# A change to a kernel

A Trainium2 kernel in raw Bass. Each change is traced through the code before it is run; then its result is given, and at the end why.

## The inputs

The reference program's inputs, by name, type and shape:

~~~text
x: float32 [625, 768]
src: int32 [10000]
dst: int32 [10000]
edge_type_34: int32 [10000]
edge_type_8: int32 [10000]
L0_gnn_W1: float32 [8, 768, 768]
L0_gnn_root1: float32 [768, 768]
L0_gnn_b1: float32 [768]
L0_gnn_W2: float32 [8, 768, 768]
L0_gnn_root2: float32 [768, 768]
L0_gnn_b2: float32 [768]
L1_gnn_W_rel: float32 [34, 768, 768]
L1_gnn_W_root: float32 [768, 768]
L1_gnn_b_rgcn: float32 [768]
L1_gnn_W_gcn: float32 [768, 768]
L1_gnn_b_gcn: float32 [768]
L2_gnn_W1: float32 [768, 768]
L2_gnn_a_src1: float32 [8, 96]
L2_gnn_a_dst1: float32 [8, 96]
L2_gnn_b1: float32 [768]
L2_gnn_W2: float32 [768, 768]
L2_gnn_a_src2: float32 [1, 768]
L2_gnn_a_dst2: float32 [1, 768]
L2_gnn_b2: float32 [768]
L3_gnn_W: float32 [64, 64]
L3_gnn_attn_l: float32 [1, 12, 64]
L3_gnn_attn_r: float32 [1, 12, 64]
L3_gnn_W_res: float32 [64, 64]
~~~

## The kernel

This version passes the check below. Parts that the changes do not touch are left out, as marked.

~~~python
from contextlib import ExitStack
import concourse.bass as bass
from concourse import mybir
ALU = mybir.AluOpType
ACT = mybir.ActivationFunctionType
AX = mybir.AxisListType
F32 = mybir.dt.float32
F32R = mybir.dt.float32r
F16 = mybir.dt.float16
I32 = mybir.dt.int32
P = 128
N, D, E = 625, 768, 10000
NG = -(-N // P)
NP = NG * P
# ... lines 15 to 17 left out
EP, EC = 125, 80
# ... lines 19 to 21 left out
H3, C3 = 12, 64
# ... lines 23 to 33 left out
def gnn_kernel(nc, a, out):
    ctx = ExitStack()
    with ctx:
# ... lines 37 to 46 left out
        R = sb("R", [P, NG, 780])
# ... lines 48 to 55 left out
        alT = arena[0:H3, 7680:8320]
# ... lines 57 to 66 left out
        RC = 10
# ... lines 68 to 114 left out
        ntl = edge([P, NG, EC])
# ... lines 116 to 120 left out
        iota128 = edge([P, EC])
# ... lines 122 to 131 left out
        oh_s = sb("oh_s", [P, 2, NP], F16)
# ... lines 133 to 142 left out
        ident = sb("ident", [P, P])
        iota = sb("iota", [P, P + 2])
        iota16 = sb("iota16", [P, NP + 1], F16)
# ... lines 146 to 153 left out
        al = sb("al", [P, 3, NG, H3])
# ... lines 155 to 162 left out
        ps = ctx.enter_context(nc.psum_tensor("ps", [P, 8, 512], F32))
        psf = ps[:].rearrange("p b n -> p (b n)")
        U = nc.dram_tensor("U", [R1 * NP, D], F32, kind="Internal").ap()
        UMAIN = R1 * TO * P
        urow_d = nc.dram_tensor("urow_d", [R1 * NP, 1], F32, kind="Internal").ap()
        h_d = nc.dram_tensor("h_d", [NP, D], F32, kind="Internal").ap()
        kinv_d = nc.dram_tensor("kinv_d", [NP, R0 + R1], F32, kind="Internal").ap()
        rows_d = nc.dram_tensor("rows_d", [3, H3, NP], F32, kind="Internal").ap()
        terms_d = nc.dram_tensor("terms_d", [3, H3, 2, NP], F32, kind="Internal").ap()
        S = {n: sem(n) for n in (
            "x_in edges_in dve_nop w64_in consts vec_ok ln_var ln_std ln_h hT_tp hT_hi hT_lo "
            "w_hi w_lo steps evac pool_idx pool_nop msg_hi msg_lo agg_pe acc_out "
# ... lines 175 to 178 left out
            "elu_v elu_m elu_e bd_z bd_tp bd_ok ft_mm ft_ev chain out_st").split()}
# ... lines 180 to 184 left out
        v_st = [sem(f"v_st{j}") for j in range(2)]
        k_in = [sem("k_in0"), sem("k_in1")]
        g_in = [sem(f"g_in{b}") for b in range(GB)]
# ... lines 188 to 193 stand in the diff
        Q_GCN = Q_L1 + 2 * (R1 + 1)
        Q_G1, Q_G2 = Q_GCN + 2, Q_GCN + 4
        Q_END = Q_G2 + 2
# ... lines 197 to 205 left out
        def lists_at(k, j=None, i=None):
            if i is None:
                return [r for n in range(5) for r in lists_at(k, None, 5 * j + n)]
            return [R1 // 2 * k + r for r in sides_at(R1 // 2, i)]
        ZR = 288
        ZN = 2 * 2 * (R0 - 1)
        assert ZN * ZR >= UMAIN - R0 * NP
        def each_further(eng, n_ov, steps):
            with eng.Fori(0, NV // NVB) as b:
                with eng.If(b * NVB < n_ov):
                    with eng.Fori(0, NVB) as i:
                        with eng.If(b * NVB + i < n_ov):
                            steps(b * NVB + i)
        def sums(c0, g=None):
            if g is None:
                return ps[:, 0:NG, :] if c0 == 0 else psf[:, 512 * NG:512 * NG + 256 * NG].rearrange("p (g n) -> p g n", g=NG)
            return psf[:, ds(512 * g, 512)] if c0 == 0 else psf[:, ds(512 * NG + 256 * g, 256)]
        @block.sync
        def _(sp):
# ... lines 225 to 227 left out
            for k, name in enumerate(("src", "dst", "edge_type_8", "edge_type_34")):
                sp.dma_start(e_i[:, k, :], a[name].rearrange("(p c) -> p c", c=EC)).then_inc(S["edges_in"], 16)
            for k, name in enumerate(("L3_gnn_W", "L3_gnn_W_res")):
                for i in range(2):
                    sp.dma_start(w64[:, k, 64 * i:64 * i + 64], a[name]).then_inc(S["w64_in"], 16)
            def load(it, o, src):
                sp.wait_ge(S["w_lo"], o + 2 * it + 1)
                sp.dma_start(raw[:, o % 2], src).then_inc(w_in[o % 2], 16)
# ... lines 236 to 239 left out
            def store(it, o, r, hf):
                for g in range(NG):
                    sp.wait_ge(S["evac"], 5 * (o + 2 * it) + g + 3)
                    sp.dma_start(U[ds(r * NP + g * P, P), hf * HALF:(hf + 1) * HALF], ust[:, g, :]).then_inc(u_st[g], 16)
            def phase(Wr, root, o, nr, after):
                def pair(it):
                    for j in range(2):
                        load(it, o + 2 + j, rel(Wr, it + 1, j))
                        store(it, o + j, it, j)
                        f = 2 * it + j + (0 if o == Q_C1 else ZN // 2)
                        sp.dma_start(U[ds(f * ZR + R0 * NP, ZR), :].rearrange("r (c n) -> (r c) n", n=256).rearrange("(t p) n -> p t n", p=96),
                                     z16[0:96].bitcast(F32).unsqueeze(1).to_broadcast([96, ZR * D // 256 // 96, 256])
                                     ).then_inc(S["u_zero"], 16)
                lo = 0
                if o == Q_C1:
                    with sp.Fori(0, 5) as it:
                        pair(it)
# ... lines 257 to 259 left out
                if o == Q_C2:
                    with sp.Fori(0, NT // 18 + 1) as it:
                        pair(it)
                    sp.wait_ge(S["key_ok"], 1)
                    sp.dma_start(urow_d.rearrange("(r n) o -> r (n o)", n=NP), urow).then_inc(S["urow_st"], 16)
                    lo = NT // 18 + 1
                with sp.Fori(lo, nr - 1) as it:
# ... lines 267 to 272 left out
            def vector(name, v):
                if v >= 2:
                    sp.wait_ge(S["vec_ok"], v - 1)
                src = a[name]
                if len(src.shape) == 2:
                    src = src.rearrange("h c -> (h c)")
                elif len(src.shape) == 3:
                    src = src.rearrange("o h c -> (o h c)")
                sp.dma_start(vec[:, v % 2, :], src.partition_broadcast(P)).then_inc(v_in[v % 2], 16)
# ... lines 282 to 322 left out
            def attention(n, v, bias):
                H, s = HEADS[n][0], A[n]
                sp.wait_ge(s["row_cp"], 1)
                sp.dma_start(rows_d[n, 0:H, :], alT[0:H, :]).then_inc(s["row_st"], 16)
# ... lines 327 to 331 left out
                def head(it, j, more):
                    hd = 2 * it + j
                    sp.wait_ge(s["row_cp"], hd + 2)
# ... lines 335 to 367 left out
        def _(pool):
            pool.memset(x[:, NG - 1, :], 0.0).then_inc(S["consts"], 1)
            pool.memset(ident[:], 0.0).then_inc(S["consts"], 1)
# ... lines 371 to 385 left out
            pool.iota(iota16[:], [[1, NP + 1]], base=0, channel_multiplier=0, allow_small_or_imprecise_dtypes=True).then_inc(S["consts"], 1)
            pool.iota(iota128[:], [[P, EC]], base=0, channel_multiplier=0, allow_small_or_imprecise_dtypes=True).then_inc(S["consts"], 1)
# ... lines 388 to 472 left out
            def q_tiles(n):
                H, s = HEADS[n][0], A[n]
# ... lines 475 to 491 left out
        def _(act):
            cp, rl = ACT.Copy, ACT.Relu
            def split(it, o):
                act.wait_ge(w_in[o % 2], 16 * (it + o // 2 + 1))
                act.wait_ge(S["steps"], 5 * (o + 2 * it) + 5)
                act.activation(w_hi[:, o % 2], raw[:, o % 2], cp).then_inc(S["w_hi"], 1)
            def evac(it, o, g, dst, stored):
                s = 5 * (o + 2 * it) + g
                act.wait_ge(S["steps"], s + 11)
                if stored is not None:
                    act.wait_ge(u_st[g], stored)
                act.activation(dst, ps[:, (o + g) % 2, 0:HALF] if len(dst.shape) == 2 else
                               ps[:, (o + g) % 2, 0:HALF].rearrange("p (h c) -> p h c", h=dst.shape[1]), cp).then_inc(S["evac"], 1)
# ... lines 505 to 507 left out
            def transpose(k, fn):
                for kt in range(KT):
                    act.wait_ge(S["hT_tp"], KT * k + kt + 1)
                    b = 2 * (kt % 2)
                    act.activation(hT_hi[:, kt, :], psf[:, 512 * b:512 * b + NP], fn).then_inc(S["hT_hi"], 1)
            def phase(o, nr, st):
                def pair(it, first=False):
                    for j in range(2):
                        split(it, o + j + 1)
                        for g in range(NG):
                            evac(it, o + j, g, ust[:, g, :], None if first and j == 0 else 16 * (st + 2 * it + j))
# ... lines 519 to 531 left out
            def relations(o, st):
# ... lines 533 to 538 left out
                def pair(it, last):
                    for rr in range(2):
                        for j in range(2):
                            end = last and rr == 1
                            if not (end and j == 1):
                                act.wait_ge(w_in[1 - j], 16 * (2 * it + rr + j + Q_REL // 2 + 1))
                                act.wait_ge(S["steps"], S_REL + 4 * TC * it + TC * (2 * rr + j) + 10)
                                act.activation(w_hi[:, 1 - j], raw[:, 1 - j], cp).then_inc(S["w_hi"], 1)
                            for g in range(TC):
                                k = TC * (2 * rr + j) + g
                                act.wait_ge(S["steps"], S_REL + 4 * TC * it + k + 11)
                                act.wait_ge(u_st[TC * j + g], 16 * (2 * it + rr + st))
                                act.activation(ust[:, TC * j + g, :], ps[:, g, 0:HALF], cp).then_inc(S["evac"], 1)
                                if TC * j + g < 3 and not end:
                                    hc_part(it + rr, 1 - rr, TC * j + g)
# ... lines 554 to 562 left out
            def further():
# ... lines 564 to 567 left out
                def tile(c):
                    r = act.value_load(ov[0:1, 0, ds(c, 1)], min_val=0, max_val=R1 - 1)
                    k = act.value_load(ov[0:1, 1, ds(c, 1)], min_val=0, max_val=TO - 1)
                    for j in range(2):
                        act.wait_ge(vw_in[j], 16 * c + 16)
                        act.activation(w_hi[:, j], raw[:, j], cp).then_inc(S["v_hi"], 1)
# ... lines 574 to 576 left out
                    for j in range(2):
                        act.wait_ge(S["v_mm"], 2 * c + j + 1)
                        act.wait_ge(v_st[j], 16 * c + 16)
                        act.activation(ust[:, j, :], ps[:, j, 0:HALF], cp).then_inc(S["v_ev"], 1)
# ... lines 581 to 584 left out
                split(0, Q_GCN)
            def messages(ph):
                with act.Fori(0, NT // GU) as it:
                    for o in range(GU):
# ... lines 589 to 591 left out
                        act.activation(msg_hi[:, o % MB, :], gat[:, o % GB, :], cp,
# ... lines 593 to 598 left out
            split(0, 0)
# ... lines 600 to 611 left out
            for s in range(NG):
                act.wait_ge(S["ct_tp"], s + 1)
                b = 4 + 2 * (s % 2)
                act.activation(CT[:, s, :], psf[:, 512 * b:512 * b + NP], cp).then_inc(S["ct_cp"], 1)
            act.wait_ge(S["deg_ok"], 1)
            act.activation(std[:], deg[:], ACT.Sqrt).then_inc(S["deg_sq"], 1)
            transpose(3, cp)
            def dense(q, dst):
                for k in range(2):
                    if q + k + 1 < Q_SPLIT[q]:
                        split(0, q + k + 1)
# ... lines 623 to 627 left out
            act.wait_ge(S["ln_c"], 1)
            act.activation(CT, CT, ACT.Ln).then_inc(S["ln_cc"], 1)
            dense(Q_G1, lambda g, k: R[:, g, 0:H2 * (C2 + 1)].rearrange("p (h c) -> p h c", c=C2 + 1)[:, 4 * k:4 * k + 4, 0:C2])
# ... lines 631 to 637 stand in the diff
                if not (isinstance(it, int) and it == 0):
                    act.wait_ge(s["row_st"], 16 * hd)
                act.wait_ge(s["row_tp"], hd + 2)
                act.activation(hrow[:, j, :], ps[0:2 * NG, 2 + j, 0:P], cp).then_inc(s["row_cp"], 1)
# ... lines 642 to 649 stand in the diff
                        act.wait_ge(s[f"rd{j % 2}"], 16 * (it + j // 2) + 16)
                    act.wait_ge(s["p_ok"], 10 * it + i + 6)
                    act.activation(zt[:, t, :], rowZ[:, j % 2, :], ACT.Identity,
                                   bias=al[:, 0, t, ds(2 * it + j, 1)]).then_inc(s["z_ok"], 1)
                def e(it, i):
# ... lines 655 to 657 left out
                    if t in ADD_DVE:
                        act.wait_ge(s["d_ok"], len(by_dve) * (2 * it + j) + by_dve.index(t) + 1)
                    else:
                        act.wait_ge(s["q_ok"], len(by_pool) * (2 * it + j) + by_pool.index(t) + 1)
                    if H > 1:
                        act.wait_ge(s["o_mm"], 10 * it + i + 1)
                    act.activation(out_tile(i % 2, i % NG), zt[:, i % NG, :], ACT.Exp).then_inc(s["p_ok"], 1)
                def heads(it, m, last):
                    for i in range(m):
# ... lines 667 to 669 left out
                        if i % NG == 3 and not last:
                            head_rows(n, it + 1, i // NG)
                for i in range(3):
                    z(0, i)
                if H == 1:
                    heads(0, NG, True)
                else:
                    with act.Fori(0, H // 2 - 1) as it:
# ... lines 678 to 683 stand in the diff
            split(0, Q_G2)
# ... lines 685 to 703 stand in the diff
            n_chain = [0]
            def link(ins):
# ... lines 706 to 722 left out
            def transpose(k, relu):
                for kt in range(KT):
                    dve.wait_ge(S["hT_hi"], KT * k + kt + 1)
                    b = 2 * (kt % 2)
                    src, hi = psf[:, 512 * b:512 * b + NP], hT_hi[:, kt, :].bitcast(F32)
                    if relu:
                        dve.scalar_tensor_tensor(hT_lo[:, kt, :], src, 0.0, hi, ALU.max, ALU.subtract).then_inc(S["hT_lo"], 1)
                    else:
                        dve.tensor_tensor(hT_lo[:, kt, :], src, hi, ALU.subtract).then_inc(S["hT_lo"], 1)
            def split(it, o):
                dve.wait_ge(S["w_hi"], o + 2 * it + 1)
                dve.tensor_tensor(w_lo[:, o % 2], raw[:, o % 2], w_hi[:, o % 2].bitcast(F32), ALU.subtract).then_inc(S["w_lo"], 1)
            def sort(between):
# ... lines 736 to 744 left out
                dve.tensor_copy(rs[:], pre[:, :, EC - 1]).then_inc(S["srt_rs"], 1)
# ... lines 746 to 764 left out
                link(dve.tensor_scalar(pos_i[:], pos[:], -1.0, None, ALU.add))
                link(dve.tensor_single_scalar(hi_i[:], pos_i[:], 7, ALU.arith_shift_right))
                link(dve.tensor_copy(hi_f[:], hi_i[:]))
# ... lines 768 to 775 stand in the diff
                        dve.wait_ge(S["srt_mm"], s - 1)
                    dve.tensor_tensor(oh_lo[0:EP, b], lo_f[:, c0:c0 + RC].unsqueeze(2).to_broadcast([EP, RC, P]),
                                      iota[0:EP, 1:P + 1].unsqueeze(1).to_broadcast([EP, RC, P]), ALU.is_equal)
                    link(dve.tensor_tensor(oh_hi[0:EP], hi_f[:, c0:c0 + RC].unsqueeze(2).to_broadcast([EP, RC, NT]),
                                           iota[0:EP, 0:NT].unsqueeze(1).to_broadcast([EP, RC, NT]), ALU.is_equal))
                    dve.tensor_tensor(val_hi[0:EP, b], oh_hi[0:EP].unsqueeze(2).to_broadcast([EP, RC, 4, NT]),
                                      vals[:, c0:c0 + RC, :].unsqueeze(3).to_broadcast([EP, RC, 4, NT]), ALU.mult).then_inc(S["srt_rhs"], 1)
                dve.wait_ge(S["srt_mm"], EC // RC)
# ... lines 784 to 786 left out
                for k in range(2):
                    ins = dve.scalar_tensor_tensor(ix_f[:, k, :], tab[:, 2 + k, :], float(NP), tab[:, 0, :], ALU.mult, ALU.add)
# ... lines 789 to 794 left out
                link(ins)
                link(dve.tensor_reduce(grp_f[:, 0:NT // GB], grp_p[:], AX.X, ALU.add))
# ... lines 797 to 805 stand in the diff
                ins.then_inc(S["cnt_oh"], 1)
            def counted():
# ... lines 808 to 818 left out
            def c_side(part):
                def side(it, stride, o):
# ... lines 821 to 825 left out
                    n = NP if part == 0 else CW
                    dve.tensor_scalar(oh_s[:, o % 2, 0:n], iota16[:, 1 + CW * part:1 + CW * part + n], tab[:, 0, ds(t, 1)],
                                      None, ALU.is_equal).then_inc(S["c_oh"], 1)
                return side
            def messages(ph):
                with dve.Fori(0, NT // GU) as it:
# ... lines 832 to 839 left out
            def sources():
                dve.wait_ge(S["c_pe"], NT + 2)
                dve.tensor_scalar(has[:, 0:512], ps[0:R1, 7, :], 1.0, None, ALU.min)
                link(dve.tensor_scalar(has[:, 512:NP], ps[0:R1, 2, CW:CW + NP - 512], 1.0, None, ALU.min))
                link(dve.tensor_tensor_scan(rank, has, has, 0.0, ALU.add, ALU.max))
                dve.tensor_tensor(key, rank, has, ALU.mult)
                link(dve.tensor_scalar(urow, rank, float(TC * P), ubase[0:R1, 1:2], ALU.is_gt, ALU.mult))
# ... lines 847 to 858 stand in the diff
                place, rel = ov_f[:, 2, 0:NV], ov_f[:, 3, 0:NV]
                link(dve.tensor_reduce(rel, ov_cmp, AX.X, ALU.add))
                link(dve.tensor_scalar(place, rel, float(R1), None, ALU.is_ge))
                link(dve.scalar_tensor_tensor(place, rel, 2.0 * R1, place, ALU.is_ge, ALU.add))
                link(dve.scalar_tensor_tensor(rel, place, -float(R1), rel, ALU.mult, ALU.add))
                dve.tensor_copy(ov[:, 0, 0:NV], rel)
                dve.tensor_copy(ov[:, 1, 0:NV], place)
                dve.tensor_copy(ov[:, 0, NV:NV + 1], ov_f[:, 1, TO * R1 - 1:TO * R1]).then_inc(S["ov_ok"], 1)
# ... lines 867 to 881 left out
            def relations(o, v, stride, side):
                split(0, o + 1)
                bias(o, v, 0)
                split(0, o + 2)
# ... lines 886 to 889 left out
                for t in range(LEAD):
                    side(0, stride, t)
                def pair(it, sides, last=False):
                    for rr in range(2):
                        for j in range(2):
                            end = last and rr == 1
                            if not (end and j == 1):
                                dve.wait_ge(S["w_hi"], Q_REL + 4 * it + 2 * rr + j + 2)
                                dve.tensor_tensor(w_lo[:, 1 - j], raw[:, 1 - j], w_hi[:, 1 - j].bitcast(F32), ALU.subtract).then_inc(S["w_lo"], 1)
                            for g in range(TC):
                                if TC * j + g < 3 and not end:
                                    hc_part(it + rr, 1 - rr, TC * j + g)
                                if sides:
                                    for t in sides_at(stride, TC * (2 * rr + j) + g, 4 * TC):
                                        if not (isinstance(it, int) and stride * it + t + LEAD >= NT):
                                            side(it, stride, t + LEAD)
                lo = (NT - LEAD) // stride
                with dve.Fori(0, lo) as it:
                    pair(it, True)
                pair(lo, True)
                with dve.Fori(lo + 1, R1 // 2 - 1) as it:
                    pair(it, False)
                pair(R1 // 2 - 1, False, True)
                counts_out(1)
            def further():
# ... lines 915 to 931 left out
                split(0, Q_GCN)
            def phase(o, nr, v, stride=0, side=None):
                def ahead(it, t):
                    if not (isinstance(it, int) and stride * it + t + LEAD >= NT):
                        side(it, stride, t + LEAD)
                def pair(it, sides):
                    for j in range(2):
                        split(it, o + j + 1)
                        if sides:
                            for i in range(5 * j, 5 * j + 5):
                                for t in sides_at(stride, i):
                                    ahead(it, t)
                lo = 0
                if side:
                    for t in range(LEAD):
                        side(0, stride, t)
                    lo = (NT - LEAD) // stride
                    with dve.Fori(0, lo) as it:
                        pair(it, True)
                    pair(lo, True)
                    lo += 1
# ... lines 953 to 963 stand in the diff
                    dve.tensor_copy(lidx[:], ps[:, 7, 0:TC * R1]).then_inc(S["l_ix"], 1)
# ... lines 965 to 973 stand in the diff
                    with dve.Fori(5, lo) as it:
                        for j in range(2):
                            split(it, o + j + 1)
# ... lines 977 to 980 left out
                    dve.wait_ge(S["w_done"], NT // GB + 2)
                if lo < nr:
# ... lines 983 to 988 stand in the diff
                dve.wait_ge(S["vec_ok"], v + 1)
            def counts_out(part):
                dve.wait_ge(S["c_pe"], NT * (part + 1) + 2)
                dve.tensor_copy(C[:, :, CW * part:CW * (part + 1)], ps[:, 2:2 + NG, 0:CW]).then_inc(S["acc_out"], 1)
            def sums_out(ph, into_x):
                dve.wait_ge(S["agg_pe"], NT * (ph + 1) + MB)
                for c0, c1 in ((0, 512), (512, D)):
                    ins = dve.tensor_tensor((R if into_x else h)[:, :, c0:c1], R[:, :, c0:c1], sums(c0), ALU.add)
                if into_x:
                    link(ins)
                    ins = dve.tensor_tensor(x[:], x[:], R[:, :, 0:D], ALU.add)
# ... lines 1000 to 1008 left out
            split(0, 0)
# ... lines 1010 to 1043 left out
            for k in range(2):
                if Q_GCN + k + 1 < Q_SPLIT[Q_GCN]:
                    split(0, Q_GCN + k + 1)
            dve.wait_ge(v_in[1], 32)
            dve.tensor_tensor(x[:], x[:], vec[:, 1, :].unsqueeze(1).to_broadcast([P, NG, D]), ALU.add).then_inc(S["vec_ok"], 1)
            dve.wait_ge(S["vec_ok"], 4)
            dve.wait_ge(S["evac"], 5 * (Q_GCN + 2) + 2)
            for g in range(NG):
                dve.tensor_scalar(R[:, g, 0:D], R[:, g, 0:D], dinv[:, g:g + 1], None, ALU.mult).then_inc(S["gcn_y"], 1)
# ... lines 1053 to 1065 left out
            dve.tensor_tensor(CT, CT, h[:, :, 0:NP], ALU.add).then_inc(S["ct_ln"], 1)
            def heads_of(n, g):
                H, c = HEADS[n]
                return R[:, g, 0:H * (c + 1)].rearrange("p (h c) -> p h c", c=c + 1) if H > 1 else R[:, g, 0:c].unsqueeze(1)
            def scores(n, v, parts):
                H, c = HEADS[n]
                for k in range(2):
                    dve.wait_ge(v_in[(v + k) % 2], 16 * ((v + k) // 2 + 1))
                for g, h0, h1, done, value in parts:
                    dve.wait_ge(done, value)
                    t = [arena[:, 2560 + 1280 * k:2560 + 1280 * k + (h1 - h0) * c].rearrange("p (h c) -> p h c", c=c) for k in range(2)]
                    for k in range(2):
                        ins = dve.tensor_tensor(t[k], heads_of(n, g)[:, h0:h1, 0:c],
                                                vec[:, (v + k) % 2, h0 * c:h1 * c].rearrange("p (h c) -> p h c", c=c), ALU.mult)
                    link(ins)
                    for k in range(2):
                        ins = dve.tensor_reduce(al[:, k, g, h0:h1], t[k], AX.X, ALU.add)
                    link(ins)
                dve.sem_inc(A[n]["al_ok"], 1)
                dve.sem_inc(S["vec_ok"], 2)
                link(dve.tensor_scalar(al[:, 2, :, 0:H], al[:, 0, :, 0:H], 0.2, None, ALU.mult))
# ... lines 1087 to 1127 left out
            def head_out(n, it, j, put, steps):
                H, c = HEADS[n]
                s = A[n]
                hd = 2 * it + j
                base = steps * hd
# ... lines 1133 to 1139 left out
            def all_heads(n, put, steps):
                H = HEADS[n][0]
                def pair(it, first, last):
                    for i in range(2 * NG):
                        leaky(n, it, i)
                        if i % NG < 3 and not last:
                            maximum(n, it + 1, i // NG, ((0, 1), (2, 3), (4,))[i % NG])
                        if i == 3 and not first:
                            head_out(n, it - 1, 1, put, steps)
                        if i == NG + 3:
                            head_out(n, it, 0, put, steps)
                for j in range(2):
                    maximum(n, 0, j, range(NG))
                pair(0, True, False)
                with dve.Fori(1, H // 2 - 1) as it:
                    pair(it, False, False)
                pair(H // 2 - 1, False, True)
                head_out(n, H // 2 - 1, 1, put, steps)
# ... lines 1158 to 1161 left out
            scores(0, 4, [(g, H2 // 2 * k, H2 // 2 * (k + 1), S["evac"], 5 * (Q_G1 + k) + g + 3) for k in range(2) for g in range(NG)])
# ... lines 1163 to 1165 left out
            link(dve.tensor_tensor(h[:], h[:], vec[:, 0, :].unsqueeze(1).to_broadcast([P, NG, D]), ALU.add))
            dve.sem_inc(S["vec_ok"], 1)
            dve.tensor_scalar(R[:, :, 0:D], h[:], 0.0, None, ALU.min).then_inc(S["elu_m"], 1)
# ... lines 1169 to 1171 left out
            dve.scalar_tensor_tensor(h[:], R[:, :, 0:D], -1.0, h[:], ALU.add, ALU.add).then_inc(S["elu_v"], 1)
            dve.wait_ge(S["elu_v"], 1)
            dve.memset(R[:, :, D:D + 1], 1.0).then_inc(S["bd_ok"], 1)
            split(0, Q_G2)
            transpose(5, False)
            split(0, Q_G2 + 1)
            dve.wait_ge(S["w_lo"], Q_G2 + 4)
            scores(1, 7, [(g, 0, 1, S["evac"], 5 * (Q_G2 + 1) + g + 3) for g in range(NG)])
# ... lines 1180 to 1183 left out
            link(dve.tensor_tensor(x[:], x[:], vec[:, 1, :].unsqueeze(1).to_broadcast([P, NG, D]), ALU.add))
# ... lines 1185 to 1192 left out
                    ins = dve.scalar_tensor_tensor(x[:, g, cols], ps[:, b + k, 0:HALF], rz[:, 0, g:g + 1], x[:, g, cols], ALU.mult, ALU.add)
                ins.then_inc(A[1]["o_ev"], 1)
            dve.wait_ge(A[1]["o_ev"], NG)
# ... lines 1196 to 1203 stand in the diff
                dve.tensor_tensor(t, o, r, ALU.mult).then_inc(s["o_r"], 1)
                dve.wait_ge(s["o_r"], base + 3)
                dve.tensor_tensor(t, t, h[:, :, cols], ALU.add).then_inc(s["o_r"], 1)
# ... lines 1207 to 1212 left out
        def _(pe):
            def transpose(k):
                for kt in range(KT):
                    b = 2 * (kt % 2)
                    if kt >= 2:
                        pe.wait_ge(S["hT_lo"], KT * k + kt - 1)
                    for g in range(NG):
                        ins = pe.transpose(psf[:, 512 * b + P * g:512 * b + P * (g + 1)], h[:, g, P * kt:P * (kt + 1)], ident[:])
                    ins.then_inc(S["hT_tp"], 1)
            def step(it, o, g):
                s = 5 * (o + 2 * it) + g
                if g == 0:
                    pe.wait_ge(S["w_lo"], o + 2 * it + 3)
                pe.wait_ge(S["evac"], s + 1)
                acc = ps[:, (o + g) % 2, 0:HALF]
                product(acc, (hT_hi, hT_lo), o % 2, slice(P * g, P * (g + 1))).then_inc(S["steps"], 1)
# ... lines 1229 to 1242 left out
            def c_side(part):
                def side(it, stride, o):
# ... lines 1245 to 1248 left out
                    if part == 0:
                        pe.matmul(ps[0:R1, 7, :], oh_rr[:, b, :], oh_s[:, b, 0:512], start=False, stop=True, skip_group_check=True)
                        pe.matmul(ps[0:R1, 2, CW:CW + NP - 512], oh_rr[:, b, :], oh_s[:, b, 512:NP], start=False, stop=True, skip_group_check=True)
                    pe.matmul(bank(g, CW), oh_d[:, b, :], oh_s[:, b, 0:CW], start=False, stop=True, skip_group_check=True).then_inc(S["c_pe"], 1)
                return side
            def messages(ph, q, i):
                pe.wait_ge(S["evac"], 5 * q + 2)
                clear(i, range(8))
                with pe.Fori(0, NT // GU) as it:
                    for o in range(GU):
# ... lines 1259 to 1261 left out
                        for part in (msg_hi, msg_lo):
                            for c0, c1 in ((0, 512), (512, D)):
# ... lines 1264 to 1266 left out
            def sort(beside):
                for s in range(EC // RC):
                    pe.wait_ge(S["srt_rhs"], s + 1)
                    for c in range(RC):
                        ins = pe.matmul(ps[:, 5, 0:4 * NT], oh_lo[0:EP, s % 2, c, :], val_hi[0:EP, s % 2, c].rearrange("p v n -> p (v n)"),
                                        start=(s + c == 0), stop=(s * RC + c == EC - 1))
                    ins.then_inc(S["srt_mm"], 1)
                    beside(s)
# ... lines 1275 to 1279 left out
            def phase(o, nr, stride=0, side=None):
                def pair(it, sides):
                    for j in range(2):
                        for g in range(NG):
                            step(it, o + j, g)
                            if sides:
                                for t in sides_at(stride, 5 * j + g):
                                    if not (isinstance(it, int) and stride * it + t >= NT):
                                        side(it, stride, t)
                lo = 0
                if side:
                    lo = NT // stride
                    with pe.Fori(0, lo) as it:
                        pair(it, True)
                    pair(lo, True)
                    pair(lo + 1, False)
                    lo += 2
                    keys()
                    for it in range(lo, nr):
                        for i in range(2 * NG):
                            step(it, o + i // NG, i % NG)
                            for r in lists_at(it - lo, None, i):
                                node_list(r, r % 2)
# ... lines 1303 to 1312 stand in the diff
                    with pe.Fori(0, 2) as it:
                        for i in range(2 * NG):
                            step(it, o + 6 + i // NG, i % NG)
# ... lines 1316 to 1319 left out
                if lo < nr:
                    with pe.Fori(lo, nr) as it:
                        pair(it, False)
                for j in range(2):
                    for g in range(NG):
                        step(0, o + 2 * nr + j, g)
            def keys():
                pe.wait_ge(S["key_ok"], 1)
                pe.wait_ge(S["acc_out"], 2)
                for g in range(NG):
                    pe.transpose(ps[:, 3, R1 * g:R1 * (g + 1)], key[:, P * g:P * (g + 1)], ident[0:R1, 0:R1])
                pe.transpose(ps[0:1, 3, R1 * NG:R1 * (NG + 1)], rank[:, NP - 1:NP], ident[0:R1, 0:R1]).then_inc(S["key_tp"], 1)
                pe.matmul(ps[:, 7, :], z16[:, 0:P], z16[:], start=True, stop=True)
# ... lines 1333 to 1339 left out
            def product(acc, part, j, kt_rows):
                n = 0
                for kt in range(KT):
                    hi, lo = (t[:, kt, kt_rows] for t in part)
                    for l, r in ((hi, w_hi), (hi, w_lo), (lo, w_hi)):
                        ins = pe.matmul(acc, l, r[:, j, kt, :], start=(n == 0), stop=(n == 3 * KT - 1))
                        n += 1
                return ins
            def relations(stride, side):
                def hc_part(it, j, i):
# ... lines 1350 to 1352 left out
                    for k in range(2):
                        kt = 2 * i + k
                        for g in range(TC):
                            ins = pe.transpose(ps[:, 7, P * (TC * k + g):P * (TC * k + g + 1)],
                                               src_rows[:, TC * j + g, P * kt:P * (kt + 1)], ident[:])
                    ins.then_inc(S["hc_tp"], 1)
                for j in range(2):
                    for g in range(NG):
                        step(0, Q_L1 + j, g)
# ... lines 1362 to 1364 left out
                def pair(it, sides, last=False):
                    for rr in range(2):
                        for j in range(2):
                            for g in range(TC):
                                k = TC * (2 * rr + j) + g
                                if g == 0:
                                    pe.wait_ge(S["w_lo"], Q_REL + 4 * it + 2 * rr + j + 3)
                                if j + g == 0:
                                    pe.wait_ge(S["hc_lo"], 6 * it + 3 * rr + 4)
                                pe.wait_ge(S["evac"], S_REL + 4 * TC * it + k + 1)
                                product(ps[:, g, 0:HALF], hc[rr], j, slice(P * g, P * (g + 1))).then_inc(S["steps"], 1)
                                if TC * j + g < 3 and not (last and rr == 1):
                                    hc_part(it + rr, 1 - rr, TC * j + g)
                                if sides:
                                    for t in sides_at(stride, k, 4 * TC):
                                        side(it, stride, t)
                lo = NT // stride
                with pe.Fori(0, lo) as it:
                    pair(it, True)
                with pe.Fori(lo, R1 // 2 - 1) as it:
# ... lines 1385 to 1387 left out
                pe.sem_inc(S["steps"], S_SKIP)
            def further():
                pe.wait_ge(S["evac"], 5 * Q_GCN + 2)
                n_ov = pe.value_load(ov[0:1, 0, NV:NV + 1], min_val=0, max_val=NV)
                def tile(c):
# ... lines 1393 to 1398 left out
                    for kt in range(KT):
                        ins = pe.transpose(ps[:, 2 + kt // 3, P * (kt % 3):P * (kt % 3 + 1)], h[:, 0, P * kt:P * (kt + 1)], ident[:])
                        if kt % 3 == 2:
# ... lines 1402 to 1410 left out
            pe.sem_inc(S["steps"], 10)
# ... lines 1412 to 1417 left out
            for k in range(2):
                ins = pe.transpose(ps[:, 4, 64 * k:64 * k + 64], w64[:, k, :], ident[0:64, 0:64])
# ... lines 1420 to 1441 left out
            for s in range(NG):
# ... lines 1443 to 1445 left out
                for g in range(NG):
                    ins = pe.transpose(psf[:, 512 * b + P * g:512 * b + P * (g + 1)], C[:, g, P * s:P * (s + 1)], ident[:])
# ... lines 1448 to 1450 left out
            for k in range(2):
                for g in range(NG):
                    step(0, Q_GCN + k, g)
            pe.wait_ge(S["gcn_y"], NG)
            pe.wait_ge(S["ct_cp"], NG)
            for i in range(2 * NG):
# ... lines 1457 to 1462 left out
                pe.matmul(acc, ident[:], R[:, j, cols], start=False, stop=True).then_inc(S["gcn_mm"], 1)
# ... lines 1464 to 1466 left out
            for k in range(2):
                for g in range(NG):
                    step(0, Q_G1 + k, g)
            def rows(n):
# ... lines 1471 to 1480 stand in the diff
                if not (isinstance(it, int) and it == 0):
                    pe.wait_ge(s["row_cp"], hd)
                pe.wait_ge(s["mx_ok"], hd + 1)
                pe.transpose(ps[0:2 * NG, 2 + j, 0:P], mcol[:, j].rearrange("p k g -> p (k g)"), ident[:]).then_inc(s["row_tp"], 1)
            def tiles_(n):
                H, c = HEADS[n]
# ... lines 1487 to 1500 left out
                with pe.Fori(0, H // 2 - 1) as it:
                    for j in range(2):
                        for t in range(NG):
                            one(it, j, t)
                            if t == 2:
                                head_rows(n, it + 1, j)
                for j in range(2):
                    for t in range(NG):
                        one(H // 2 - 1, j, t)
# ... lines 1510 to 1515 stand in the diff
            pe.wait_ge(S["hT_lo"], 6 * KT)
            for k in range(2):
# ... lines 1518 to 1523 stand in the diff
                if g >= 2:
                    pe.wait_ge(A[1]["o_ev"], g - 1)
                for k, (c0, c1) in enumerate(((0, HALF), (HALF, D + 1))):
# ... lines 1527 to 1530 left out
            pe.wait_ge(S["ln_h"], 4 * NG)
            transpose(6)
# ... lines 1533 to 1548 stand in the diff
    import concourse.bacc as _bacc
    from concourse import mybir as _mybir
    from concourse.bass_utils import run_bass_kernel_spmd as _run
# ... lines 1552 to 1557 left out
    out = nc.dram_tensor("out_x", (N, D), _mybir.dt.float32, kind="ExternalOutput").ap()
# ... lines 1559 to 1561 left out
~~~

## The check

Each version is built for the chip and then run in the instruction-level simulator with its race detector on. The run must end, and the outputs must be finite and agree with the reference within bounds. A version can fail by a data race, a semaphore race, a deadlock, NaN or inf, wrong values, a read of memory that it has not written, or a refusal by the build. The simulator fills memory that was never written with NaN and refuses most reads of bytes that still belong to an earlier tile. The race detector takes semaphore waits and drains, with what follows from them, as order. Queue order serves between TensorE's matmuls and transposes, except in the row-tile case below; on another engine it does not order a compute instruction's write after an earlier compute instruction's read, whatever the distance. It also counts as data races, when nothing orders them, two engines on one PSUM bank and 32-partition quadrant, reads included; two matmuls from different row tiles of one tiling mode into one bank and quadrant; and two Pool instructions in which different Q7 cores both read or both write the same 16 partitions, the cores being counted from each operand's start partition. A wait on an engine's compute instruction covers its earlier compute instructions. Most reads of SBUF or PSUM bytes last written under another tensor's name are refused, padding included.

## Change 1, to the kernel above

~~~diff
--- before.py
+++ after.py
@@ -188,6 +188,7 @@
         A = [{m: sem(f"{m}_{n}") for m in ("al_ok row_tp row_cp row_st rs0 rd0 rm0 mx mx_ok q_ok z_ok l_ok d_ok p_ok o_mm o_ev"
                                            + (" rs1 rd1 rm1 o_r" if n != 1 else "")).split()} for n in range(3)]
         ADD_DVE = ()
+        FT_BANK = (0, 4, 6)
         HEADS = ((H2, C2), (1, D), (H3, C3))
         Q_C1, Q_C2 = 0, 2 * (R0 + 1)
         Q_L1 = 2 * Q_C2
@@ -631,7 +632,7 @@
             def rows(n):
                 H, s = HEADS[n][0], A[n]
                 act.wait_ge(s["row_tp"], 1)
-                act.activation(alT[0:H, :], psf[0:H, 0:NP], cp).then_inc(s["row_cp"], 1)
+                act.activation(alT[0:H, :], psf[0:H, 1024:1024 + NP], cp).then_inc(s["row_cp"], 1)
             def head_rows(n, it, j):
                 s = A[n]
                 hd = 2 * it + j
@@ -642,8 +643,6 @@
             def tiles_(n, out_tile):
                 H, s = HEADS[n][0], A[n]
                 act.sem_inc(s["z_ok"], 10)
-                for j in range(min(H, 2)):
-                    head_rows(n, 0, j)
                 def z(it, i):
                     j, t = i // NG, i % NG
                     if t == 0:
@@ -678,6 +677,8 @@
                         heads(it, 2 * NG, False)
                     heads(H // 2 - 1, 2 * NG, True)
             rows(0)
+            for j in range(2):
+                head_rows(0, 0, j)
             tiles_(0, lambda b, t: pt[:, b, :])
             act.wait_ge(S["elu_m"], 1)
             act.activation(R[:, :, 0:D], R[:, :, 0:D], ACT.Exp).then_inc(S["elu_e"], 1)
@@ -685,19 +686,23 @@
             transpose(5, cp)
             dense(Q_G2, lambda g, k: R[:, g, k * HALF:(k + 1) * HALF])
             rows(1)
+            head_rows(1, 0, 0)
             tiles_(1, lambda b, t: h[:, t, 0:NP])
             ln(3)
             transpose(6, rl)
             for i in range(2 * NG):
-                g = i // 2
+                g = i % NG
                 act.wait_ge(S["ft_mm"], i + 1)
-                src = psf[:, 1024 * (i % 4):1024 * (i % 4) + D]
-                if i % 2 == 0:
+                src = psf[:, FT_BANK[i % 3] * 512:FT_BANK[i % 3] * 512 + D]
+                if i < NG:
                     act.activation(R[:, g, :].rearrange("p (h c) -> p h c", c=C3 + 1)[:, :, 0:C3],
                                    src.rearrange("p (h c) -> p h c", c=C3), cp).then_inc(S["ft_ev"], 1)
                 else:
                     act.activation(h[:, g, :], src, cp).then_inc(S["ft_ev"], 1)
-            rows(2)
+                if i == NG + 1:
+                    rows(2)
+                if i >= 2 * NG - 2:
+                    head_rows(2, 0, i - 2 * NG + 2)
             tiles_(2, lambda b, t: pt[:, b, :])
         @block.vector
         def _(dve):
@@ -768,8 +773,8 @@
                 link(dve.scalar_tensor_tensor(lo_f[:], hi_f[:], -float(P), pos[:], ALU.mult, ALU.add))
                 for s in range(EC // RC):
                     b, c0 = s % 2, s * RC
-                    if s in (1, 4):
-                        between(s // 4)
+                    if s in (1, 4, 6):
+                        between((1, 4, 6).index(s))
                     if s >= 1:
                         dve.wait_ge(S["srt_rhs"], s)
                     if s >= 2:
@@ -797,9 +802,10 @@
                 dve.tensor_copy(grp[:], grp_f[:, 0:NT // GB]).then_inc(S["srt_tab"], 1)
             def one_hot_dst(b, t):
                 return dve.tensor_scalar(oh_d[:, b, :], iota16[:, 1:P + 1], tab[:, 1, ds(t, 1)], None, ALU.is_equal)
-            def one_hots():
+            def one_hots(between):
                 dve.tensor_tensor(oh_all, iota[:, 1:P + 1].unsqueeze(1).to_broadcast([P, NT, P]),
                                   tab[:, 1, :].unsqueeze(2).to_broadcast([P, NT, P]), ALU.is_equal)
+                between()
                 for k, n, o in ((2, R0, 0), (3, R1, R0)):
                     ins = dve.tensor_tensor(oh_r[:, :, o:o + n], iota[:, 0:n].unsqueeze(1).to_broadcast([P, NT, n]),
                                             tab[:, k, :].unsqueeze(2).to_broadcast([P, NT, n]), ALU.is_equal)
@@ -847,12 +853,13 @@
                 link(dve.scalar_tensor_tensor(urow, rank, ubase[0:R1, 0:1], urow, ALU.add, ALU.add))
                 dve.sem_inc(S["key_ok"], 1)
                 counts_out(0)
-            def further_list():
+            def keys():
                 dve.wait_ge(S["key_tp"], 1)
                 dve.tensor_copy(keyT[:].rearrange("p t r -> p (t r)"), ps[:, 3, 0:NG * R1])
                 for k in range(TO):
                     ins = dve.tensor_scalar(ov_f[:, 0, R1 * k:R1 * (k + 1)], ps[0:1, 3, NG * R1:(NG + 1) * R1], float((TC + k) * P), None, ALU.is_gt)
                 link(ins)
+            def further_list():
                 link(dve.tensor_tensor_scan(ov_f[:, 1, :], ov_f[:, 0, :], ov_f[:, 0, :], 0.0, ALU.add, ALU.max))
                 link(dve.tensor_tensor(ov_cmp, ov_f[:, 1, :].unsqueeze(1).to_broadcast([1, NV, TO * R1]),
                                        iota[0:1, 0:NV].unsqueeze(2).to_broadcast([1, NV, TO * R1]), ALU.is_le))
@@ -953,11 +960,12 @@
                     sources()
                     pair(lo, False)
                     lo += 1
-                    further_list()
+                    keys()
                     for it in range(lo, nr):
                         for j in range(2):
-                            split(it, o + j + 1)
-                            for r in lists_at(it - lo, j):
+                            for n, r in enumerate(lists_at(it - lo, j)):
+                                if n == 2:
+                                    split(it, o + j + 1)
                                 list_one_hot(r, r % 2)
                     lo = nr
                     dve.wait_ge(S["l_pe"], R1 + 2)
@@ -965,9 +973,9 @@
                 if o == Q_C1:
                     split(0, o + 1)
                     sort(lambda k: split(0, o + 2 + k))
-                    one_hots()
-                    split(0, o + 4)
-                    with dve.Fori(2, 5) as it:
+                    one_hots(lambda: split(0, o + 5))
+                    split(0, o + 6)
+                    with dve.Fori(3, 5) as it:
                         pair(it, False)
                     counted()
                     lo = 5 + NT // GU // 2
@@ -983,6 +991,8 @@
                     with dve.Fori(lo, nr) as it:
                         pair(it, False)
                 split(0, o + 2 * nr + 1)
+                if side:
+                    further_list()
                 split(0, o + 2 * nr + 2)
                 bias(o + 2 * nr, v, 0)
                 bias(o + 2 * nr, v, 1).then_inc(S["vec_ok"], 1)
@@ -1196,8 +1206,7 @@
             dve.memset(R[:, :, :].rearrange("p g (h c) -> p g h c", c=C3 + 1)[:, :, :, C3:C3 + 1], 1.0).then_inc(S["bd_ok"], 1)
             ln(3)
             transpose(6, True)
-            scores(2, 10, [(g, 0, H3, S["ft_ev"], 2 * g + 1) for g in range(NG)])
-            dve.wait_ge(S["ft_ev"], 2 * NG)
+            scores(2, 10, [(g, 0, H3, S["ft_ev"], g + 1) for g in range(NG)])
             def residual(hd, o, r, s, base):
                 t = kinv[:]
                 cols = ds(hd * C3, C3)
@@ -1303,10 +1312,12 @@
                     lo = nr
                 if o == Q_C1:
                     pair(0, False)
-                    sort(lambda k: step(0, o + 2 + k // NG, k % NG))
-                    for k in range(EC // RC, 2 * NG):
-                        step(0, o + 2 + k // NG, k % NG)
-                    pair(2, False)
+                    def steps(k0, k1):
+                        for k in range(k0, k1):
+                            step(0, o + 2 + k // NG, k % NG)
+                    n = EC // RC
+                    sort(lambda k: steps(3 * k // 2, 3 * (k + 1) // 2))
+                    steps(3 * n // 2, 4 * NG)
                     pe.wait_ge(S["srt_tab"], 1)
                     pe.wait_ge(S["cnt_oh"], 1)
                     pe.matmul(ps[:, 6, :], z16[:, 0:P], z16[:], start=True, stop=True)
@@ -1471,10 +1482,8 @@
                 H, s = HEADS[n][0], A[n]
                 pe.wait_ge(s["al_ok"], 1)
                 for g in range(NG):
-                    ins = pe.transpose(psf[0:H, P * g:P * (g + 1)], al[:, 0, g, 0:H], ident[:])
+                    ins = pe.transpose(psf[0:H, 1024 + P * g:1024 + P * (g + 1)], al[:, 0, g, 0:H], ident[:])
                 ins.then_inc(s["row_tp"], 1)
-                for j in range(min(H, 2)):
-                    head_rows(n, 0, j)
             def head_rows(n, it, j):
                 s = A[n]
                 hd = 2 * it + j
@@ -1510,6 +1519,8 @@
             for n in range(3):
                 pe.sem_inc(A[n]["p_ok"], 10)
             rows(0)
+            for j in range(2):
+                head_rows(0, 0, j)
             tiles_(0)
             pe.wait_ge(S["elu_v"], 1)
             transpose(5)
@@ -1518,6 +1529,7 @@
                 for g in range(NG):
                     step(0, Q_G2 + k, g)
             rows(1)
+            head_rows(1, 0, 0)
             pe.wait_ge(A[1]["p_ok"], NG + 10)
             for g in range(NG):
                 b = 4 + 2 * (g % 2)
@@ -1533,16 +1545,20 @@
             pe.wait_ge(S["hT_lo"], 7 * KT)
             pe.wait_ge(S["bd_ok"], 1)
             for i in range(2 * NG):
-                g, k = i // 2, i % 2
-                if i >= 4:
-                    pe.wait_ge(S["ft_ev"], i - 3)
+                g, k = i % NG, i // NG
+                if i >= 3:
+                    pe.wait_ge(S["ft_ev"], i - 2)
                 for kt in range(KT):
-                    o = 1024 * (i % 4) + P * kt
+                    o = FT_BANK[i % 3] * 512 + P * kt
                     rows_ = slice(P * g, P * (g + 1))
                     for m, (l, r) in enumerate(((hT_hi, bd_hi), (hT_hi, bd_lo), (hT_lo, bd_hi))):
                         ins = pe.matmul(psf[:, o:o + P], l[:, kt, rows_], r[:, k, :], start=(m == 0), stop=(m == 2))
                 ins.then_inc(S["ft_mm"], 1)
-            rows(2)
+                if i == NG + 1:
+                    rows(2)
+                if i >= 2 * NG - 2:
+                    head_rows(2, 0, i - 2 * NG + 2)
+            pe.wait_ge(S["ft_ev"], 2 * NG)
             tiles_(2)
 def kernel(**inputs):
     import numpy as _np
~~~

### Trace

1. The hunks in order.
 - `FT_BANK = (0, 4, 6)`: a new tuple of PSUM bank numbers.
 - ACT `rows`: reads psf columns 1024:1664 (banks 2, 3), was 0:640.
 - ACT `tiles_`, `rows(0)`, `rows(1)`: the first `head_rows` calls move to the callers, ahead of `act.sem_inc(s["z_ok"], 10)`.
 - ACT ft loop: g-major becomes k-major, three bank pairs, with `rows(2)` and `head_rows(2, 0, .)` inside.
 - DVE `sort`: a third split at s = 6. `one_hots` takes a split in its middle.
 - DVE `further_list`: cut into `keys()` and the rest; list one-hots now surround the split; the rest moves behind `split(0, o + 2 * nr + 1)`.
 - DVE C1: the pair loop starts at 3.
 - DVE `scores(2)`: waits g + 1; the `ft_ev` 2·NG wait is gone.
 - PE C1: steps are spread at 3 per 2 sort passes.
 - PE `rows`, `head_rows`, ft loop: mirrors of ACT, plus a `ft_ev` wait before `tiles_(2)`.

2. DVE split counts in C1 (o = 0). Before sort come splits 0 and 1. `(1, 4, 6).index(s)` gives 0, 1, 2, so splits 2, 3, 4. `one_hots` gives 5, then `split(0, o + 6)`. `Fori(3, 5)` gives `split(it, o + j + 1)` = 7, 8, 9, 10. Each appears once.

3. PE step counts. `steps(3 * k // 2, 3 * (k + 1) // 2)` for k = 0..7 gives ranges 0–1, 1–3, 3–4, 4–6, 6–7, 7–9, 9–10, 10–12; then 12–20. All 20 steps of groups 2..5 are issued once, as the ten steps and `pair(2)` were. The following `Fori(0, 2)` starts at group 6.

4. Can sort and steps block each other? Step group X needs split X. `w_lo` carries a credit of 2, since load o waits `o + 1` for split o−2. `steps` carries 10.
 - PE pass s = 3 issues k = 4 and 5. k = 5 opens group 3 and needs split 3. DVE performs it at the top of s = 4, before that pass's wait on `srt_mm`. It needs ACT split 3, `steps` ≥ 20, so 10 real steps: `pair(0)`.
 - DVE split 4 at s = 6 needs ACT split 4, which follows evac 10..14 and wants 15 real steps, so k = 0..4. PE has those by pass 3, whose right-hand side came at DVE s = 3. Closed.
 - PE pass 7 issues k = 10, 11 in group 4, after split 4. k = 12 (s = 22) needs evac 20, behind ACT split 5: 20 real steps and raw 5, whose load needs split 3. Present.
 - k = 15 needs split 5, inside `one_hots`. It waits on ACT split 5 only, hence on k ≤ 9. Split 6 needs k ≤ 14 and split 4's release of its raw slot. No cycle.
 The left-out lines after PE `sort` are unchanged.

5. `one_hots(between)`: does PE still see `oh_all`? `ins.then_inc(S["cnt_oh"], 1)` is later on DVE, and a wait on it covers earlier DVE instructions.

6. The list phase. `lists_at(it - lo, j)` must have at least three entries or the split is never reached. With R1 = 34 by the `edge_type_34` name, 17 lists spread over ten positions give about 8 or 9 per j. The `sides_at` body is left out, but the five-position halves must together cover R1 // 2 lists.
 Is there a cycle? PE group X needs split X, which DVE issues at entry 2 of group X−1. Entries 0 and 1 of group X can need only node lists at the end of group X−1. Split X+1 needs steps through X−1. Entry 2 needs a node list in group X, whose steps have split X. The first group's split comes from `pair(lo, False)`. It advances.

7. `keys()` ends in `link(ins)`, after the `keyT` copy, so the one-hots read settled data. `further_list` then reads `ov_f[:, 0]`, linked. Could `ov_f` or `ov_cmp` share bytes with something written between? Their declarations are left out; no printed line shows it. Could a DVE wait before the new place depend on `ov_ok`? The printed ones are `l_pe`, `w_hi` and the list waits; the only printed reads of `ov` are in `further`, behind GCN.

8. `rows` in banks 2, 3. Previous users are the `hT` transposes; `pe.wait_ge(S["hT_lo"], 6 * KT)` and `7 * KT` come before `rows(1)` and `rows(2)`, and `al_ok` follows all Q_G1 evacuations for `rows(0)`. 128-column writes at 1024 + 128g stay inside a bank.
 Question: `head_rows(n, 0, 0)` writes bank 2 with no `row_cp` wait when `it == 0`. Can it strike ACT's copy into `alT`? PE waits `mx_ok` ≥ hd + 1. `maximum` is left out, but the printed chain is `row_cp` 1 → store to `rows_d` → `row_st`, with row loads `rs0`/`rs1` behind it. A maximum over source nodes needs the broadcast row from `rows_d`. On that reading, `mx_ok` follows the copy.

9. Moving `z_ok` + 10 behind the first `head_rows`. A cycle would need `maximum(n, 0, j)` to wait on that credit, or SP to wait on it before loading `rs1`. `z_ok` is raised for reads of `rowZ`, filled by `rd` after `hrow`. No printed line puts it ahead of `mx_ok`; SP lines 327–331 are left out.

10. The ft loop. PE i ≥ 3 waits `ft_ev` ≥ i − 2, so evacuation i − 3, same bank pair, is complete. Pairs 0–1, 4–5, 6–7 hold 768 columns, 1.5 banks each; 128-column products never straddle. First use of 4–7 follows n = 1's reads, since `ln_h` 4·NG and `hT_lo` 7·KT come after them. ACT i < 5 writes `R[:, g]` from k = 0, i ≥ 5 writes `h[:, g]` from k = 1: matching the old parity. `h` was last read by PE transpose(6), before these products.

11. The interleave. After i = 6, PE `rows(2)` waits `al_ok`, DVE wants `ft_ev` 5, already fed by PE i ≤ 4. ACT evacuates 6, then `rows(2)`. PE i = 7, 8 need `ft_ev` 5, 6. After i = 8, PE waits `mx_ok` 1, fed by `row_cp` 1. ACT evacuates 7, 8, then waits `row_tp` 2. PE i = 9 needs `ft_ev` 7, satisfied by evacuation 6. Both orders match; no cycle. Concurrent banks are 0, 1, 4–7 against 2, 3.

12. The removed DVE wait. `residual` reads `h`, written by ACT i = 5..9. `head_out` on DVE runs after `leaky` and `o_mm`. `o_mm` follows PE's `pe.wait_ge(S["ft_ev"], 2 * NG)`, and ACT's z and Exp follow its ft copies in order. `R[:, g]` is complete at `ft_ev` g + 1, as `scores` asks. Closed.

13. The early start of attention 2 now writes `alT`, row buffers and maximum scratch while PE still reads `hT` and `bd` for i = 7..9. Whether they share bytes lies in left-out declarations. The printed score scratch at arena 2560:5120 already overlapped the ft products in time in the passing version; this does not settle `alT` at 7680:8320.

14. Weighing. Counts and bank reuse balance everywhere printed, and no cycle appears. The riskiest new access is `head_rows(n, 0, 0)` writing bank 2 after ACT's `alT` read, closed by `pe.wait_ge(s["mx_ok"], hd + 1)` through `row_cp` and `row_st`. The residual risk is hidden aliasing under the new overlap, which would be a data race. A pass is the forecast.

Verdict before the run: it passes the check (chance of passing: 75 in 100).

### Result

The version passed the check.

## Why change 1 passed

A near version failed with a data race:

~~~text
PsumBankConflict: PSUM bank conflict (core 0): PE WRITE(ps) and the earlier Activation READ(ps) both use PSUM bank 6, partitions 0-31, and nothing orders them: the earlier instruction is Activation instruction #1015 and engine PE is only synchronized with Activation instructions through #1013.
Prior Instruction I-3431 : ACT Activation wait:S[ft_mm]>=9 out=[dt.float32@h_set+2304:[[3840, 128], [1, 768]]] in=[dt.float32@ps_set+3072:[[4096, 128], [1, 768]], 0, 1, 0] func=ActivationFunctionType.Copy  update:S[ft_ev]++1
[cut]
~~~

From that version to this one:

~~~diff
--- before.py
+++ after.py
@@ -1559,4 +1559,5 @@
                 if i >= 2 * NG - 2:
                     head_rows(2, 0, i - 2 * NG + 2)
+            pe.wait_ge(S["ft_ev"], 2 * NG)
             tiles_(2)
 def kernel(**inputs):
~~~

The weakest place is the hand-over from the ft loop to `tiles_(2)` on PE. Inside the loop, `pe.wait_ge(S["ft_ev"], i - 2)` asks for 7 at most (i = 9), which covers ACT's copy i = 6. The last three copies, i = 7, 8, 9, use `FT_BANK` entries 4, 6, 0 and are still uncovered.

The near version had no wait there. Its message names ACT's copy with `ft_mm` >= 9, so i = 8; column 3072 is bank 6. After i = 8 the loop's PE writes go only to banks 2 and 3 (`head_rows`) and 0 and 1 (i = 9), so the PE write must come from `tiles_(2)`, whose PSUM writes are in left-out lines. PE was ordered only through ACT #1013, likely the `rows(2)` copy two instructions earlier, reached through `row_cp`, the row load and `mx_ok`.

The added `pe.wait_ge(S["ft_ev"], 2 * NG)` asks for all ten copies first. Two engines on one bank and quadrant must be ordered: the stated check and the PSUM page of the Trainium skill both say so, and the latter adds that hardware does not arbitrate. In the passing kernel before the change, DVE's `ft_ev` wait of `2 * NG` after `scores` likely reached PE through `mx_ok`.

The trace in hindsight. The forecast was right, but by incomplete reasons. Step 12 quoted the deciding line and used it only for DVE's reads of `h`. Step 10 checked bank reuse inside the loop, and step 14 ranked bank 2 riskiest; no step tested `tiles_(2)` against ACT's last reads of banks 4, 6 and 0.

Step 13: "score scratch at arena 2560:5120" is too wide; with 12 × 64 = 768 columns each, attention 2 uses 2560:3328 and 3840:4608. The other numbers recount correctly. Step 7 places `further` "behind GCN"; its printed PE wait of `5 * Q_GCN + 2` and its closing `split(0, Q_GCN)` put it before the GCN products, though still after the new place of `further_list`.

Steps 6 (R1 = 34 from a name), 7, 8, 9 and 13 rested on left-out lines or a guess. The pass settles their doubts about aliasing and cycles for the simulator; the message's synchronization through #1013 fits step 8's chain.

To carry over. When a PSUM loop is reordered and its closing wait moves or goes, check the first writes after the loop against the last evacuations, which the in-loop waits (here through copy 6 of 0 to 9) do not cover.
